# A change to a kernel

A Trainium2 kernel in raw Bass. Each change is traced through the code before it is run; then its result is given, and at the end why.

## The inputs

From the reference program:

~~~python
kernel_name = 'mk_seq_preln_d2_jaxref_r8_e3ba84'
~~~

The reference program's inputs, by name, type and shape:

~~~text
L0_attn_x: float32 [16, 512, 128]
L0_attn_Wq: float32 [128, 128]
L0_attn_bq: float32 [128]
L0_attn_Wk: float32 [128, 128]
L0_attn_bk: float32 [128]
L0_attn_Wv: float32 [128, 128]
L0_attn_bv: float32 [128]
L0_attn_Wo: float32 [128, 128]
L0_attn_bo: float32 [128]
L0_attn_m: float32 [16]
L0_ffn_gate_w: float32 [8, 128]
L0_ffn_gate_bias: float32 [8]
L0_ffn_w1: float32 [8, 128, 128]
L0_ffn_w3: float32 [8, 128, 128]
L0_ffn_w2: float32 [8, 128, 128]
L0_ffn_sw1: float32 [256, 128]
L0_ffn_sw3: float32 [256, 128]
L0_ffn_sw2: float32 [128, 256]
L1_attn_Wq: float32 [128, 128]
L1_attn_Wk: float32 [128, 128]
L1_attn_Wv: float32 [128, 128]
L1_attn_Wo: float32 [128, 128]
L1_ffn_norm_weight: float32 [128]
L1_ffn_router_weight: float32 [16, 128]
L1_ffn_router_bias: float32 [16]
L1_ffn_fc1_weight: float32 [16, 512, 128]
L1_ffn_fc1_bias: float32 [16, 512]
L1_ffn_fc2_weight: float32 [16, 128, 512]
L1_ffn_fc2_bias: float32 [16, 128]
~~~

## The kernel

This version passes the check below. Parts that the changes do not touch are left out, as marked.

~~~python
import numpy as np
import concourse.bass as bass
import concourse.mybir as mybir
from contextlib import ExitStack
F32, BF16, F16, I32, I16 = mybir.dt.float32, mybir.dt.bfloat16, mybir.dt.float16, mybir.dt.int32, mybir.dt.int16
ALU = mybir.AluOpType
ACT = mybir.ActivationFunctionType
X = mybir.AxisListType.X
P = 128
BATCH, SEQ, D = 16, 512, 128
Q = SEQ // P
TOK = BATCH * SEQ
TILES = TOK // P
HEADS, HD = 16, 8
E0, TOPK, SHARED = 8, 2, 2
U0 = E0 + SHARED
E1, FF = 16, 512
# ... lines 18 to 20 left out
EPS = 1e-5
# ... lines 22 to 24 left out
PARTS = 3
# ... lines 26 to 28 left out
FILLS = HEADS // 2 * 5
# ... lines 30 to 32 left out
def build_kernel(nc, a, out):
    ctx = ExitStack()
    with ctx:
        def sb(name, shape, dt=F32):
            return ctx.enter_context(nc.sbuf_tensor(name, shape, dt))
        early = ExitStack()
        def sb1(name, shape, dt=F32):
            return early.enter_context(nc.sbuf_tensor(name, shape, dt))
        def sem(name):
            return ctx.enter_context(nc.semaphore(name))
# ... lines 43 to 47 left out
        facc = ctx.enter_context(nc.psum_tensor("facc", [P, 512], F32))
        ba = [ctx.enter_context(nc.psum_tensor(f"ba{i}", [P, 512], F32)) for i in range(3)]
        bo = ctx.enter_context(nc.psum_tensor("bo", [P, 512], F32))
        ident = sb("ident", [P, P])
# ... lines 52 to 62 left out
        norm_col = sb("norm_col", [P, 1])
# ... lines 64 to 69 left out
        m_b = sb1("m_b", [P, HEADS])
# ... lines 71 to 82 left out
        router_w = sb1("router_w", [P, E1])
# ... lines 84 to 92 left out
        rt = sb1("rt", [P, Q, 2 * HEADS])
        f_n = sb1("f_n", [P, Q, D])
        f_nT = sb1("f_nT", [P, SEQ])
        kvq = sb1("kvq", [P, Q, 3 * D])
        sq = sb1("sq", [P, Q, 2 * D])
        qnT = sb1("qnT", [P, SEQ])
# ... lines 99 to 110 left out
        sil = sb1("sil", [P, 2, SEQ])
        gd = sb1("gd", [P, 2, Q, D])
        hh = sb1("hh", [P, 2, SEQ])
        b_st = sb1("b_st", [P, Q, 6])
        b_mv = sb1("b_mv", [P, Q, 2])
        b_ve = sb1("b_ve", [P, Q])
        b_rs = sb1("b_rs", [P, Q])
        b_n = sb1("b_n", [P, Q, D])
        b_nT = sb1("b_nT", [P, SEQ])
        qkp = sb1("qkp", [P, 2, PARTS, SEQ], BF16)
        qkr = sb1("qkr", [P, 2, SEQ])
        vp = sb1("vp", [P, Q, HEADS, 32])
        QT = sb1("QT", [P, HEADS, SEQ], BF16)
        KT = sb1("KT", [P, HEADS, SEQ], BF16)
        nm = sb1("nm", [P, Q, HEADS])
        nmr = sb1("nmr", [P, Q, HEADS])
        nmp = sb1("nmp", [P, 2, Q, PARTS, HEADS // 2], BF16)
        nmT = sb1("nmT", [PARTS * HEADS // 2, 2, SEQ], BF16)
        probs = sb1("probs", [P, 3, 5, SEQ])
        oT = sb1("oT", [P, SEQ])
# ... lines 131 to 138 stand in the diff
        idx_pc = sb("idx_pc", [P, E1, CC], I32)
        cur = [sb(f"cur{i}", [P, CC], I32) for i in range(4)]
        logits_gj = sb("logits_gj", [P, 8, P])
        gates1 = sb("gates1", [P, TILES, E1])
        gmax = sb("gmax", [P, TILES])
        choice = ExitStack()
        def sb2(name, shape, dt=F32):
            return choice.enter_context(nc.sbuf_tensor(name, shape, dt))
# ... lines 147 to 149 left out
        def sb3(name, shape, dt=F32):
            return search.enter_context(nc.sbuf_tensor(name, shape, dt))
# ... lines 152 to 166 left out
        tile_of = sb2("tile_of", [P, 8, GJ, E1])
# ... lines 168 to 207 left out
        S = {n: sem(n) for n in names}
# ... lines 209 to 214 left out
        first, beside = 3, [4] * (U0 - 2) + [3, 2]
# ... lines 216 to 235 left out
        def _(sp):
# ... lines 237 to 247 left out
            sp.dma_start(norm_col[:], a["L1_ffn_norm_weight"].rearrange("(d o) -> d o", o=1)).then_inc(S["s_wback"], 16)
# ... lines 249 to 251 left out
            sp.dma_start(router_b[:], bcast_rows(a["L1_ffn_router_bias"], E1)).then_inc(S["s_wback"], 16)
            def part_dmas(b):
                for w in range(2):
                    sp.wait_ge(S["s_p3"], 2 * b + w + 1)
                    apart(sp)
                    sp.dma_start(qk_parts[b, w].rearrange("c p t -> p c t")[:, 0:PARTS], qkp[:, w]).then_inc(S["s_qkw"], 16)
                sp.dma_start(qk_parts[b, 1].rearrange("c p t -> p c t")[:, PARTS:], qkp[:, 1, 0:PARTS - 1]).then_inc(S["s_qkw"], 16)
                sp.wait_ge(S["s_qkw"], 48 * b + 48)
                apart(sp)
            def back_dmas(b, half):
                if isinstance(b, int) and b == 0:
                    sp.wait_ge(S["s_pad"], 3)
                else:
                    sp.wait_ge(S["s_st"], FILLS * b - (1 - half) * FILLS // 2)
                    apart(sp)
                heads = slice(half * HEADS // 2, (half + 1) * HEADS // 2)
                for shift in range(PARTS):
                    r = slice(shift * PARTS * HD, (shift + 1) * PARTS * HD)
                    for t, w, part in ((QT, 0, 0), (KT, 1, shift)):
                        rows = qk_parts[b, w, part:part + PARTS].rearrange("c (d h) t -> (c d) h t", h=HEADS)
                        sp.dma_start(t[r, heads], rows[:, heads]).then_inc(S[f"s_qk{half}"], 16)
            def max_dmas(b, half):
                sp.wait_ge(S["s_nmT"], 2 * b + half + 1)
                apart(sp)
                n = HEADS // 2
                for c in range(PARTS):
                    sp.dma_start(QT[MX_ROW + c:MX_ROW + c + 1, half * n:(half + 1) * n], nmT[c * n:(c + 1) * n, half, :])\
                      .then_inc(S[f"s_mx{half}"], 16)
            def row_dmas(b):
                sp.wait_ge(S["s_row"], b + 1)
                apart(sp)
                sp.dma_start(xn_rows[bass.ts(b, SEQ)].rearrange("(q p) c -> p q c", p=P)[:, :, 0:D], row[:]).then_inc(S["s_rowd"], 16)
            def residual_dmas(b):
                sp.wait_ge(S["s_x3"], b + 1)
                apart(sp)
                x3b = x3[:, b * Q:(b + 1) * Q] if isinstance(b, int) else x3[:, bass.ts(b, Q)]
                sp.dma_start(out_rows[bass.ts(b, SEQ)].rearrange("(q p) c -> p q c", p=P), x3b).then_inc(S["s_x3d"], 16)
# ... lines 289 to 293 left out
            def both(step, b):
                step(b, 0)
                step(b, 1)
            load_x(1)
            part_dmas(0)
            both(back_dmas, 0)
            load_x(2)
            both(max_dmas, 0)
            part_dmas(1)
            both(back_dmas, 1)
            with sp.Fori(1, BATCH - 2) as i:
# ... lines 305 to 319 stand in the diff
            residual_dmas(n)
            row_dmas(n)
            sp.wait_ge(S["s_rowd"], 16 * BATCH)
# ... lines 323 to 336 left out
            with sp.Fori(1, E1 // 2) as i:
# ... lines 338 to 341 left out
            sp.wait_ge(S["s_sc"], 16 * CC * E1)
            sp.wait_ge(S["s_x3d"], 16 * BATCH)
        @block.gpsimd
        def _(pool):
# ... lines 346 to 350 left out
            for t in (ident, identb):
# ... lines 352 to 358 left out
            const(pool.affine_select(blockdiag[:], blockdiag[:], [[-HD, HEADS], [0, HD]], ALU.is_ge, 0.0, base=0, channel_multiplier=1))
            const(pool.affine_select(blockdiag[:], blockdiag[:], [[HD, HEADS], [0, HD]], ALU.is_ge, 0.0, base=HD - 1, channel_multiplier=-1))
# ... lines 361 to 365 left out
            def power(dst, src, ready, done, count):
                pool.wait_ge(S[ready], count)
                pool.tensor_tensor(dst, src, mhalf[:, 0:src.shape[-1]], ALU.pow).then_inc(S[done], 1)
            def add_gated(f, e):
                pool.wait_ge(S["s_gd"], ADDED * f + e + 1)
                pool.wait_ge(S["s_x1g"], ADDED * f + e)
# ... lines 372 to 379 stand in the diff
                        pool.wait_ge(S["s_x"], 16 * g + 16)
# ... lines 381 to 388 stand in the diff
                    add_gated(f, E0)
            def y_phase(b, f, r, t):
                if r is not None:
                    power(b_rs[:], b_ve[:], "s_varb", "s_rsb", r + 1)
                if r is not None:
                    for w in range(2):
                        pool.wait_ge(S["s_r1"], 2 * r + w + 1)
                        apart(pool)
# ... lines 397 to 402 stand in the diff
            for m in range(1 - GJ, GJ):
                if m == 1 - GJ:
                    const(pool.memset(same_e[:], 0.0))
                    const(pool.memset(earlier_e[:], 0.0))
                const(pool.affine_select(same_e[:], same_e[:], [[-1, P]], ALU.not_equal, 1.0, base=E1 * m, channel_multiplier=1))
                if m > 0:
                    const(pool.affine_select(earlier_e[:], earlier_e[:], [[-1, P]], ALU.not_equal, 1.0, base=E1 * m, channel_multiplier=1))
            pool.wait_ge(S["s_l1c"], BATCH)
            pool.wait_ge(S["s_rowd"], 16 * BATCH)
# ... lines 412 to 415 left out
            pool.tensor_copy(tile_of[:], tcol[:, :, :, None].to_broadcast([P, 8, GJ, E1])).then_inc(S["s_ec"], 1)
# ... lines 417 to 421 left out
            pool.tensor_tensor(digit_by[:], weight[:, :, None].to_broadcast([P, 8, 3]), sides[:, None, :].to_broadcast([P, 8, 3]), ALU.mult)\
# ... lines 423 to 427 left out
            pool.tensor_scalar(ahead[:, :, 2], weight[:], -3.0, 0.5, ALU.mult, ALU.add).then_inc(S["s_ec"], 1)
# ... lines 429 to 437 left out
            pool.wait_ge(S["s_x3d"], 16 * BATCH)
# ... lines 439 to 461 left out
        def scores(pe, b, n, by_key):
            pair, f = divmod(n, 5)
# ... lines 464 to 495 left out
        def _(pe):
# ... lines 497 to 504 left out
            def f_kvq(f, half):
                pe.wait_ge(S["s_nT1"], f + 1)
                for q in range(2 * half, 2 * half + 2):
                    if q == 0:
                        pe.wait_ge(S["s_hh"], U0 * f)
                    if q == 1:
                        pe.wait_ge(S["s_gd"], ADDED * f)
                    if q == 3:
                        pe.wait_ge(S["s_kvqe"], Q * f + 1)
                    pe.matmul(fa[(q + 1) % 3][:, 0:3 * D], lhsT=f_nT[:, q * P:(q + 1) * P], rhs=w_kvq[:],
                              start=True, stop=True).then_inc(S["s_kvq"], 1)
            def f_kv(f):
# ... lines 517 to 521 left out
                for q in range(Q):
                    last = pe.transpose(fa[0][:, q * P:(q + 1) * P], kvq[:, q, 2 * D:3 * D], ident[:])
                last.then_inc(S["s_qT"], 1)
            def f_kvo(f):
                pe.wait_ge(S["s_kvm"], f + 1)
                pe.matmul(fa[1][:, 0:D], lhsT=kvm[:], rhs=w_o0[:], start=True, stop=True).then_inc(S["s_kvo"], 1)
            def f_out(f):
# ... lines 529 to 533 left out
            def f_turn_x1(f):
                pe.wait_ge(S["s_x1n"], f + 1)
                transposes(fa[0], f_n, "s_T2")
            def f_gate(f):
                pe.wait_ge(S["s_nT2"], f + 1)
                for q in range(Q):
                    last = pe.matmul(fa[1][:, q * E0:(q + 1) * E0], lhsT=f_nT[:, q * P:(q + 1) * P], rhs=gate_w[:], start=True, stop=True)
# ... lines 541 to 552 stand in the diff
                pe.wait_ge(S["s_hh"], U0 * b + e + 1)
                if e == 1:
                    pe.wait_ge(S["s_x2"], b)
                    pe.wait_ge(S["s_vp"], b)
# ... lines 557 to 562 left out
            def r_turn(r):
# ... lines 564 to 567 left out
                transposes(facc, b_n, "s_T3")
            def r_q(r):
                pe.wait_ge(S["s_nT3"], r + 1)
                pe.matmul(facc[:], lhsT=w_qk[:, 0].rearrange("p d h -> p (d h)"), rhs=b_nT[:], start=True, stop=True).then_inc(S["s_q"], 1)
            def r_k(r):
                pe.wait_ge(S["s_r1"], 2 * r + 1)
                pe.matmul(facc[:], lhsT=w_qk[:, 1].rearrange("p d h -> p (d h)"), rhs=b_nT[:], start=True, stop=True).then_inc(S["s_k"], 1)
            def r_v(r):
                pe.wait_ge(S["s_r1"], 2 * r + 2)
                for q in range(Q):
                    last = pe.matmul(facc[:, q * D:(q + 1) * D], lhsT=b_nT[:, q * P:(q + 1) * P], rhs=w_v1[:], start=True, stop=True)
                last.then_inc(S["s_v"], 1)
            def t_turn(t):
                pe.wait_ge(S["s_norm"], 4 * t + 4)
                transposes(bo, ao, "s_aTt")
            def t_out(t):
                pe.wait_ge(S["s_aT"], t + 1)
# ... lines 585 to 605 stand in the diff
                for q in range(Q):
                    last = pe.transpose(bo[:].bitcast(BF16)[0:PARTS * HEADS // 2, q * P:(q + 1) * P],
                                        nmp[:, half, q].rearrange("p c h -> p (c h)"), identb[:])
                last.then_inc(S["s_nmt"], 1)
            def x_phase(f, b, t, g):
                def fill(n):
                    if b is None:
                        return
                    if n == 0:
                        pe.wait_ge(S["s_qk0"], 16 * 2 * PARTS * (b + 1))
                        pe.wait_ge(S["s_exp"], FILLS * b)
                    if n == FILLS // 2:
                        pe.wait_ge(S["s_qk1"], 16 * 2 * PARTS * (b + 1))
                    if n >= 3:
                        pe.wait_ge(S["s_red"], FILLS * b + n - 2)
# ... lines 621 to 624 left out
                if f is not None:
                    up(f, 0)
# ... lines 627 to 632 stand in the diff
                    def next_fill():
                        n = next(fills, None)
# ... lines 635 to 643 left out
                    if t is not None and e in T_STEPS:
                        T_STEPS[e](t)
# ... lines 646 to 648 left out
                if b is not None:
                    turn_maxima(b, 0)
                if f is not None:
                    down(f, U0 - 1)
# ... lines 653 to 671 stand in the diff
                    else:
                        pe.wait_ge(S["s_norm"], 4 * b + k)
                    for blk in range(Q):
# ... lines 675 to 729 stand in the diff
            pe.wait_ge(S["s_gj"], 1)
            for g in range(8):
                last = pe.transpose(fa[g // 4][:, (g % 4) * P:(g % 4 + 1) * P], logits_gj[:, g], ident[:])
# ... lines 733 to 747 left out
            for g in range(8):
                last = pe.transpose(fa[g // 4][:, (g % 4) * P:(g % 4 + 1) * P], place[:, g * P:(g + 1) * P], ident[:])
            last.then_inc(S["s_slT"], 1)
            lists_of = [ba[0], ba[1], ba[2], bo]
            for half in range(2):
                pe.wait_ge(S["s_hot"], half + 1)
                pe.wait_ge(S["s_hot_t"], half + 1)
                for c in range(half * W // 2, (half + 1) * W // 2, 4):
                    last = pe.matmul(lists_of[c // 4 % 4][:, 0:P], lhsT=hot_hi[:, c // 4].rearrange("p h e -> p (h e)"),
                                     rhs=stairs[:, c // 4].rearrange("p w l e -> p (w l e)"),
                                     start=c < E1, stop=c >= W - E1)
            last.then_inc(S["s_list"], 1)
            def pe_turn(e, k):
                pe.wait_ge(S[f"s_got{k}"], 8 * CC * (e - k + 2))
                for c in range(CC):
                    last = pe.transpose(fa[0][:, c * P:(c + 1) * P], got[k][:, c, 0:D], ident[:])
# ... lines 764 to 781 left out
            with pe.Fori(0, E1 // 2 - 1) as i:
                pe_expert(2 * i, 0)
                pe_expert(2 * i + 1, 1)
            pe_expert(E1 - 2, 0)
            pe_expert(E1 - 1, 1, False)
        @block.scalar
        def _(act):
            def copy(dst, src, ready, n, done):
                act.wait_ge(S[ready], n)
                act.activation(dst, src, ACT.Copy).then_inc(S[done], 1)
            act.wait_ge(S["s_wfront"], FW)
            act.activation(inv_scaling[:], m_b[:], ACT.Exp, scale=-1.0).then_inc(S["s_scal"], 1)
# ... lines 794 to 799 stand in the diff
                        act.wait_ge(S["s_hh"], U0 * f + max(e - 1, 0))
                        act.activation(sil[:, e % 2], fa[0][:], ACT.Silu).then_inc(S["s_sil"], 1)
                    if f is not None and e >= 2:
# ... lines 803 to 806 left out
                        for q in range(Q):
                            last = act.activation(gd[:, e % 2, q], down_bank(e - 2)[:, q * D:(q + 1) * D], ACT.Copy, scale=gates[:, q, e - 2:e - 1])
                        last.then_inc(S["s_gd"], 1)
# ... lines 810 to 818 stand in the diff
                    act.wait_ge(S["s_x1g"], ADDED * f + ADDED - 2)
                    copy(gd[:, E0 % 2], down_bank(E0)[:].rearrange("p (q d) -> p q d", q=Q), "s_ym", U0 * f + E0 + 1, "s_gd")
# ... lines 821 to 862 stand in the diff
                if r is not None:
                    act.wait_ge(S["s_pv"], 4 * r)
                    copy(vp[:, :, :, 0:HD], facc[:].rearrange("p (q h d) -> p q h d", q=Q, h=HEADS), "s_v", r + 1, "s_vp")
            looped(act, x_phase, y_phase)
            act.wait_ge(S["s_rowd"], 16 * BATCH)
            act.wait_ge(S["s_g1x"], 1)
            act.activation(gates1[:], gates1[:], ACT.Exp).then_inc(S["s_g1e"], 1)
            for first, data in ((0, high16), (8, low16)):
                for i in range(first, first + 8):
# ... lines 872 to 882 left out
            def turned(e, k):
                act.activation(fb1c[k][:], fb1[:, e], ACT.Copy).then_inc(S["s_bc1"], 1)
                act.wait_ge(S["s_xet"], e + 1)
                act.activation(xe[k][:], fa[0][:], ACT.Copy, scale=norm_col[:]).then_inc(S["s_xe"], 1)
# ... lines 887 to 894 left out
            with act.Fori(0, E1 // 2 - 1) as i:
                act_expert(2 * i, 0)
                act_expert(2 * i + 1, 1)
            act_expert(E1 - 2, 0)
            act_expert(E1 - 1, 1, False)
        @block.vector
        def _(dve):
# ... lines 902 to 904 left out
                def start(self, b):
                    assert self.n in (0, self.per), self.n
                    self.b, self.n = b, 0
# ... lines 908 to 928 left out
            fc, mc, rc, tc = Steps("s_fc", 59), Steps("s_mstep", 6), Steps("s_rstep", 8), Steps("s_tc", 11)
            def stats(step, x, st, mv):
                for q in range(Q):
                    step(dve.bn_stats(st[:, q], x[:, q]), q == Q - 1)
                for q in range(Q):
                    step(dve.bn_aggr(mv[:, q], st[:, q]), q == Q - 1)
            def center(dst, x, mv, rs, done):
                for q in range(Q):
                    last = dve.tensor_scalar(dst(q), x[:, q], mv[:, q, 0:1], rs[:, q:q + 1], ALU.subtract, ALU.mult)
                last.then_inc(S[done], 1)
# ... lines 939 to 941 left out
            dve.memset(vp[:, :, :, HD:HD + 1], 1.0).then_inc(S["s_pad"], 1)
# ... lines 943 to 946 left out
            dve.reciprocal(inv_scaling[:], inv_scaling[:]).then_inc(S["s_scal"], 1)
            dve.wait_ge(S["s_scal"], 4)
            dve.wait_ge(S["s_one"], 1)
            dve.tensor_tensor(kv_scale[:], blockdiag[:], inv_scaling[:, :, None].to_broadcast([P, HEADS, HD]), ALU.mult).then_inc(S["s_scal"], 1)
            dve.wait_ge(S["s_scal"], 5)
            def f_norm(f):
# ... lines 953 to 955 left out
                dve.tensor_scalar(f_ve[:, 0:Q], f_mv[:, :, 1], EPS, None, ALU.add).then_inc(S["s_varf"], 1)
# ... lines 957 to 959 left out
            def f_bias(f, half):
                for q in range(2 * half, 2 * half + 2):
                    dve.wait_ge(S["s_kvq"], Q * f + q + 1)
                    dve.tensor_tensor(kvq[:, q], fa[(q + 1) % 3][:, 0:3 * D], b_kvq[:], ALU.add).then_inc(S["s_kvqe"], 1)
# ... lines 964 to 981 left out
            def f_kvm(f):
                dve.wait_ge(S["s_kvt"], f + 1)
                dve.tensor_tensor(kvm[:], fa[2][:, 0:P], kv_scale[:].rearrange("p h d -> p (h d)"), ALU.mult).then_inc(S["s_kvm"], 1)
            def f_x1(f):
# ... lines 986 to 991 left out
                dve.tensor_scalar(f_ve[:, 0:Q], f_mv[:, :, 1], EPS, None, ALU.add).then_inc(S["s_varf"], 1)
                dve.wait_ge(S["s_rsf"], 2 * f + 2)
                center(lambda q: f_n[:, q], x1, f_mv, f_rs, "s_x1n")
            def f_logits(f):
                dve.wait_ge(S["s_lgm"], f + 1)
                dve.tensor_copy(lg[:], fa[1][:, 0:Q * E0].rearrange("p (q e) -> p q e", q=Q)).then_inc(S["s_lge"], 1)
                dve.wait_ge(S["s_lge"], f + 1)
                fc(dve.tensor_reduce(lm[:], lg[:], X, ALU.max))
                dve.tensor_tensor(lg[:], lg[:], lm[:, :, None].to_broadcast([P, Q, E0]), ALU.subtract).then_inc(S["s_lgx"], 1)
            def f_gates(f):
                dve.wait_ge(S["s_exf"], f + 1)
                bc = lambda t, q: t[:, q, :, None].to_broadcast([P, Q // 2, E0, E0])
                fc.halves(lambda q: dve.tensor_reduce(ls[:, q], sc[:, q], X, ALU.add))
                fc.halves(lambda q: dve.reciprocal(ls[:, q], ls[:, q]))
                fc.halves(lambda q: dve.tensor_tensor(sc[:, q], sc[:, q], ls[:, q, None].to_broadcast([P, Q // 2, E0]), ALU.mult))
                fc.halves(lambda q: dve.tensor_tensor(bs[:, q], sc[:, q], gate_b[:, None, :].to_broadcast([P, Q // 2, E0]), ALU.add))
                others = lambda q: bs[:, q, None, :].to_broadcast([P, Q // 2, E0, E0])
                fc.halves(lambda q: dve.tensor_tensor(eq[:, q], others(q), bc(bs, q), ALU.is_equal))
                fc.halves(lambda q: dve.tensor_tensor(gt[:, q], others(q), bc(bs, q), ALU.is_gt))
            def f_rank(f):
                fc.halves(lambda q: dve.tensor_tensor(eq[:, q], eq[:, q], below[:, None].to_broadcast([P, Q // 2, E0, E0]), ALU.mult))
                fc.halves(lambda q: dve.tensor_tensor(gt[:, q], gt[:, q], eq[:, q], ALU.add))
                fc.halves(lambda q: dve.tensor_reduce(rank[:, q], gt[:, q], X, ALU.add))
                fc.join()
                dve.scalar_tensor_tensor(gates[:], rank[:], TOPK - 0.5, sc[:], ALU.is_lt, ALU.mult).then_inc(S["s_gates"], 1)
            def product(f, e):
# ... lines 1018 to 1020 left out
                dve.tensor_tensor(hh[:, e % 2], sil[:, e % 2], fa[1][:], ALU.mult).then_inc(S["s_hh"], 1)
            def maxima(b, n):
                pair, f = divmod(n, 5)
                h, bank = 2 * pair + (f // 2 if f < 4 else 0), ba[n % 3]
                dve.wait_ge(S["s_S"], FILLS * b + n + 1)
                if f in (0, 2):
                    last = dve.tensor_reduce(nm[:, 3, h:h + 1], bank[:], X, ALU.max, negate=True)
                elif f in (1, 3):
                    dve.tensor_reduce(nm[:, 2, h:h + 1], bank[:, 0:384], X, ALU.max, negate=True)
                    last = dve.tensor_reduce(nm[:, 0, h:h + 1], bank[:, 384:512], X, ALU.max, negate=True)
# ... lines 1031 to 1064 stand in the diff
                    if step == 0:
                        dve.wait_ge(S["s_red"], FILLS * b + (half + 1) * FILLS // 2)
                        mc(dve.tensor_copy(nmp[:, half, :, 0], nm[:, :, heads]), False)
                    elif step == 1:
                        mc.last()
                        mc(dve.tensor_tensor(nmr[:, :, heads], nm[:, :, heads], nmp[:, half, :, 0], ALU.subtract), False)
                    elif step == 2:
# ... lines 1072 to 1074 left out
                        mc.last()
                        dve.tensor_tensor(nmp[:, half, :, 2], nmr[:, :, heads], nmp[:, half, :, 1], ALU.subtract).then_inc(S["s_nmp"], 1)
                if b is not None:
# ... lines 1078 to 1088 stand in the diff
                        f_center(g)
                    if b is not None:
                        for n in fills_of[e]:
# ... lines 1092 to 1099 stand in the diff
                if f is not None:
                    dve.wait_ge(S["s_ym"], U0 * f + U0)
                    dve.wait_ge(S["s_x1g"], ADDED * f + ADDED)
                    dve.tensor_tensor(x3_of(f), facc[:].rearrange("p (q d) -> p q d", q=Q), x1[:], ALU.add).then_inc(S["s_x2"], 1)
            def r_norm(r):
                rc.start(r)
                if isinstance(r, int) and r == 0:
                    dve.wait_ge(S["s_wback"], BW)
                    for w, t in enumerate((w_q1, w_k1)):
                        dve.tensor_copy(w_qk[:, w], t[:].rearrange("p (h d) -> p d h", d=HD)).then_inc(S["s_wqk"], 1)
                dve.wait_ge(S["s_x2"], r + 1)
                apart(dve)
                stats(rc, x3_of(r), b_st, b_mv)
                dve.tensor_scalar(b_ve[:], b_mv[:, :, 1], EPS, None, ALU.add).then_inc(S["s_varb"], 1)
            def r_center(r):
                dve.wait_ge(S["s_rsb"], r + 1)
                center(lambda q: b_n[:, q], x3_of(r), b_mv, b_rs, "s_lnb")
# ... lines 1117 to 1169 stand in the diff
            x_phase(None, None, None, 0)
            y_whole(None, 0, None, None)
            x_phase(0, None, None, 1)
# ... lines 1173 to 1175 left out
            with dve.Fori(1, BATCH - 2) as i:
# ... lines 1177 to 1179 left out
            n = BATCH - 1
# ... lines 1181 to 1187 left out
            dve.wait_ge(S["s_l1c"], BATCH)
            dve.wait_ge(S["s_rowd"], 16 * BATCH)
# ... lines 1190 to 1194 left out
            dve.tensor_tensor(gates1[:], logits_flat[:], gmax[:, :, None].to_broadcast([P, TILES, E1]), ALU.subtract).then_inc(S["s_g1x"], 1)
            ks = Steps("s_keys", 9)
            ks.start(0)
            ks(dve.tensor_reduce(own4[:], ident[:].rearrange("p (h e) -> p e h", e=4), X, ALU.add))
# ... lines 1199 to 1213 left out
            def digits(first, data, key):
                for i in range(8):
                    if i == 0:
                        dve.tensor_copy(cand[:], base3[:]).then_inc(S["s_cand"], 1)
                    else:
                        dve.scalar_tensor_tensor(cand[:], digit_by[:, i - 1], digit[:], base3[:], ALU.mult, ALU.add).then_inc(S["s_cand"], 1)
                    dve.wait_ge(S["s_cand"], first + i + 1)
# ... lines 1221 to 1227 left out
                    dve.wait_ge(S["s_tot"], first + i + 1)
                    sr(dve.scalar_tensor_tensor(okm[:], fa[2][:, 0:3], 0.0, targets[:], ALU.add, ALU.is_ge, accum_out=digit[:]))
                sr(dve.scalar_tensor_tensor(key[:], digit[:], 1.0, key[:], ALU.mult, ALU.add))
            def set_targets():
                dve.tensor_scalar(targets[:, 0:2], ones[:, 0:2], target[:], None, ALU.mult).then_inc(S["s_set"], 1)
                dve.tensor_scalar(targets[:, 2:3], target[:], 2.0, -float(TOK), ALU.mult, ALU.add).then_inc(S["s_set"], 1)
# ... lines 1234 to 1271 left out
            dve.tensor_tensor(place[:], place[:], chosen[:], ALU.mult).then_inc(S["s_rc"], 1)
# ... lines 1273 to 1299 left out
            dve.reciprocal(gsum[:], gsum[:]).then_inc(S["s_gn"], 1)
            dve.wait_ge(S["s_gn"], 1)
            dve.tensor_tensor(gates1[:], gates1[:], gsum[:, :, None].to_broadcast([P, TILES, E1]), ALU.mult).then_inc(S["s_gn"], 1)
            dve.wait_ge(S["s_list"], 1)
            for q, bank in enumerate([ba[0], ba[1], ba[2], bo]):
                dve.tensor_tensor(diag[:, q], bank[:, 0:P].rearrange("p (w l e) -> p w l e", w=2, e=4),
                                  own4[:, None, None, :].to_broadcast([P, 2, 16, 4]), ALU.mult).then_inc(S["s_diag"], 1)
# ... lines 1307 to 1312 left out
            dve.scalar_tensor_tensor(part_sum[:], parts[:, :, 1], float(P), parts[:, :, 0], ALU.mult, ALU.add).then_inc(S["s_found"], 1)
            dve.wait_ge(S["s_found"], 3)
            dve.tensor_tensor(idx[:], part_sum[:], known[:], ALU.add).then_inc(S["s_idx"], 1)
            def dve_expert(e, k, refill=True):
# ... lines 1317 to 1327 left out
                dve.tensor_tensor(contrib[k % 2][:], ysum[k % 2][:], gate[k % 2][:, :, None].to_broadcast([P, CC, D]), ALU.mult).then_inc(S["s_con"], 1)
# ... lines 1329 to 1374 left out
~~~

## The check

Each version is built for the chip and then run in the instruction-level simulator with its race detector on. The run must end, and the outputs must be finite and agree with the reference within bounds. A version can fail by a data race, a semaphore race, a deadlock, NaN or inf, wrong values, a read of memory that it has not written, or a refusal by the build. The simulator fills memory that was never written with NaN and refuses most reads of bytes that still belong to an earlier tile. The race detector takes semaphore waits and drains, with what follows from them, as order. Queue order serves between TensorE's matmuls and transposes, except in the row-tile case below; on another engine it does not order a compute instruction's write after an earlier compute instruction's read, whatever the distance. It also counts as data races, when nothing orders them, two engines on one PSUM bank and 32-partition quadrant, reads included; two matmuls from different row tiles of one tiling mode into one bank and quadrant; and two Pool instructions in which different Q7 cores both read or both write the same 16 partitions, the cores being counted from each operand's start partition. A wait on an engine's compute instruction covers its earlier compute instructions. Most reads of SBUF or PSUM bytes last written under another tensor's name are refused, padding included.

## Change 1, to the kernel above

~~~diff
--- before.py
+++ after.py
@@ -131,8 +131,14 @@
         rden = sb1("rden", [P, Q, 4])
         ao = sb1("ao", [P, Q, D])
         row = sb1("row", [P, Q, D])
-        b_rs2 = sb1("b_rs2", [P, Q])
-        b_sc = sb1("b_sc", [P, Q])
+        t_st = sb1("t_st", [P, Q, 6])
+        t_mv = sb1("t_mv", [P, Q, 2])
+        t_ve = sb1("t_ve", [P, Q])
+        t_rs = sb1("t_rs", [P, Q])
+        t_rs2 = sb1("t_rs2", [P, Q])
+        t_sc = sb1("t_sc", [P, Q])
+        rowT = sb1("rowT", [P, SEQ])
+        warm = sb1("warm", [P, 1])
         early.close()
         W = TOK // 8
         idx = sb("idx", [P, 4, 16], I32)
@@ -305,15 +311,17 @@
                 load_x(i + 2)
                 residual_dmas(i - 1)
                 both(max_dmas, i)
+                part_dmas(i + 1)
+                back_dmas(i + 1, 0)
                 row_dmas(i - 1)
-                part_dmas(i + 1)
-                both(back_dmas, i + 1)
+                back_dmas(i + 1, 1)
             n = BATCH - 1
             residual_dmas(n - 2)
             both(max_dmas, n - 1)
+            part_dmas(n)
+            back_dmas(n, 0)
             row_dmas(n - 2)
-            part_dmas(n)
-            both(back_dmas, n)
+            back_dmas(n, 1)
             residual_dmas(n - 1)
             both(max_dmas, n)
             row_dmas(n - 1)
@@ -372,8 +380,6 @@
                 pool.tensor_tensor(x1[:], x1[:], gd[:, e % 2], ALU.add).then_inc(S["s_x1g"], 1)
             def x_phase(f, b, t, g):
                 for e in range(U0):
-                    if t is not None and e == 5:
-                        power(b_rs[:], b_ve[:], "s_vart", "s_rst", 2 * t + 1)
                     if g is not None and e == 3:
                         power(f_rs[:, 0:Q], f_ve[:, 0:Q], "s_varf", "s_rsf", 2 * g + 1)
                     if g is not None and e == 5:
@@ -381,8 +387,6 @@
                         pool.wait_ge(S["s_wfront"], FW)
                         pool.wait_ge(S["s_x1"], g)
                         pool.tensor_tensor(xres[:], xin[:], b_o0[:, None, :].to_broadcast([P, Q, D]), ALU.add).then_inc(S["s_xres"], 1)
-                    if t is not None and e == 7:
-                        power(b_rs2[:], b_ve[:], "s_vart", "s_rst", 2 * t + 2)
                     if f is not None and e >= 2:
                         add_gated(f, e - 2)
                 if f is not None:
@@ -397,6 +401,9 @@
                         pool.tensor_copy(qkp[:, w, 1], qkr[:, w]).then_inc(S["s_p2"], 1)
                         pool.wait_ge(S["s_p2"], 2 * r + w + 1)
                         pool.tensor_tensor(qkp[:, w, 2], qkr[:, w], qkp[:, w, 1], ALU.subtract).then_inc(S["s_p3"], 1)
+                if t is not None:
+                    power(t_rs[:], t_ve[:], "s_vart", "s_rst", 2 * t + 1)
+                    power(t_rs2[:], t_ve[:], "s_vart", "s_rst", 2 * t + 2)
                 if f is not None:
                     power(f_rs[:, 0:Q], f_ve[:, 0:Q], "s_varf", "s_rsf", 2 * f + 2)
             looped(pool, x_phase, y_phase)
@@ -541,12 +548,14 @@
                 last.then_inc(S["s_lgm"], 1)
             def up(b, e):
                 if e == 0:
-                    pe.wait_ge(S["s_exf"], b + 1)
+                    pe.wait_ge(S["s_nT2"], b + 1)
                 else:
                     pe.wait_ge(S["s_sil"], U0 * b + e)
                 pe.matmul(fa[0][:], lhsT=w1[:, e], rhs=f_nT[:], start=True, stop=True).then_inc(S["s_h1"], 1)
             def up3(b, e):
-                if e > 0:
+                if e == 0:
+                    pe.wait_ge(S["s_lge"], b + 1)
+                else:
                     pe.wait_ge(S["s_hh"], U0 * b + e)
                 pe.matmul(fa[1][:], lhsT=w3[:, e], rhs=f_nT[:], start=True, stop=True).then_inc(S["s_h3"], 1)
             def down(b, e):
@@ -585,21 +594,30 @@
                 for q in range(Q):
                     last = pe.matmul(bo[:, q * D:(q + 1) * D], lhsT=b_nT[:, q * P:(q + 1) * P], rhs=w_o1[:], start=True, stop=True)
                 last.then_inc(S["s_wo"], 1)
-            def t_turn_row(t):
+            def t_turn_row(t, r):
                 pe.wait_ge(S["s_row"], t + 1)
+                if r is not None:
+                    pe.wait_ge(S["s_r1"], 2 * r + 2)
+                else:
+                    pe.wait_ge(S["s_vp"], BATCH)
                 for q in range(Q):
-                    last = pe.transpose(bo[:, q * P:(q + 1) * P], row[:, q, 0:D], ident[:])
+                    last = pe.transpose(facc[:, q * P:(q + 1) * P], row[:, q, 0:D], ident[:])
                 last.then_inc(S["s_T4"], 1)
             def t_router(t):
                 pe.wait_ge(S["s_nT4"], t + 1)
                 for q in range(Q):
-                    last = pe.matmul(bo[:, q * E1:(q + 1) * E1], lhsT=b_nT[:, q * P:(q + 1) * P], rhs=router_w[:], start=True, stop=True)
+                    last = pe.matmul(facc[:, q * E1:(q + 1) * E1], lhsT=rowT[:, q * P:(q + 1) * P], rhs=router_w[:], start=True, stop=True)
                 last.then_inc(S["s_l1"], 1)
-            T_STEPS = {1: t_turn, 2: t_out, 8: t_turn_row, 9: t_router}
+            T_STEPS = {1: t_turn, 2: t_out}
+            def turn_outputs(b, k):
+                pe.wait_ge(S["s_oT"], 4 * b + k + 1)
+                for q in range(Q):
+                    last = pe.transpose(bo[:, q * P:(q + 1) * P], oT[:, q * P:(q + 1) * P], ident[:])
+                last.then_inc(S["s_tr"], 1)
             def turn_maxima(b, half):
                 pe.wait_ge(S["s_nmp"], 2 * b + half + 1)
                 if half == 0:
-                    pe.wait_ge(S["s_l1c"], b)
+                    pe.wait_ge(S["s_x3"], b)
                 else:
                     pe.wait_ge(S["s_nmT"], 2 * b + 1)
                 apart(pe)
@@ -627,6 +645,8 @@
                 fill(1)
                 if f is not None:
                     up3(f, 0)
+                if t is not None:
+                    turn_outputs(t, 3)
                 fill(2)
                 for e in range(U0):
                     fills = iter(fills_of[e])
@@ -653,19 +673,21 @@
                 if g is not None:
                     f_turn_x(g)
             def y_phase(b, f, r, t):
-                def pair_scores(pair, between=None):
-                    if pair == 0:
-                        pe.wait_ge(S["s_mx0"], 16 * PARTS * (b + 1))
-                        pe.wait_ge(S["s_red"], FILLS * (b + 1))
-                    if pair == HEADS // 4:
-                        pe.wait_ge(S["s_mx1"], 16 * PARTS * (b + 1))
-                    for n in range(5 * pair, 5 * pair + 5):
-                        if between and n == 5 * pair + 3:
-                            between()
+                def fills(*ns):
+                    if b is None:
+                        return
+                    for n in ns:
+                        if n == 0:
+                            pe.wait_ge(S["s_mx0"], 16 * PARTS * (b + 1))
+                            pe.wait_ge(S["s_red"], FILLS * (b + 1))
+                        if n == FILLS // 2:
+                            pe.wait_ge(S["s_mx1"], 16 * PARTS * (b + 1))
                         if n >= 3:
                             pe.wait_ge(S["s_exp"], FILLS * b + n - 2)
                         scores(pe, b, n, True)
-                def outputs(k):
+                def outputs(k, *beside):
+                    if b is None:
+                        return
                     pe.wait_ge(S["s_exp"], FILLS * b + 10 * k + 10)
                     if k == 0:
                         pe.wait_ge(S["s_nmT"], 2 * b + 2)
@@ -675,55 +697,58 @@
                         for j in range(4):
                             last = pe.matmul(bo[32 * j:32 * j + 32, blk * P:], lhsT=vp[:, blk, 4 * k + j],
                                              rhs=prob_block(4 * k + j, blk), start=blk == 0, stop=blk == Q - 1)
-                    last.then_inc(S["s_pv"], 1)
-                def turn_outputs(k):
-                    pe.wait_ge(S["s_oT"], 4 * b + k + 1)
-                    for q in range(Q):
-                        last = pe.transpose(bo[:, q * P:(q + 1) * P], oT[:, q * P:(q + 1) * P], ident[:])
-                    last.then_inc(S["s_tr"], 1)
+                        if blk == Q - 1:
+                            last.then_inc(S["s_pv"], 1)
+                        fills(*beside[blk:blk + 1])
                 def if_b(step, *args):
                     if b is not None:
-                        step(*args)
-                def if_f(step):
+                        step(b, *args)
+                def if_f(step, *args):
                     if f is not None:
-                        step(f)
+                        step(f, *args)
                 def if_r(step):
                     if r is not None:
                         step(r)
-                if_b(lambda: turn_maxima(b, 1))
-                if_f(lambda f: f_kvq(f, 0))
-                if b is None:
-                    if_f(lambda f: f_kvq(f, 1))
-                    if_r(r_turn)
-                    if_r(r_q)
-                else:
-                    pair_scores(0, lambda: if_f(lambda f: f_kvq(f, 1)))
-                    if_r(r_turn)
-                    pair_scores(1, lambda: if_r(r_q))
-                    pair_scores(2)
+                def if_t(step, *args):
+                    if t is not None:
+                        step(t, *args)
+                if_f(f_kvq, 0)
+                fills(0, 1, 2)
+                if_f(f_kvq, 1)
+                fills(3, 4)
+                if_b(turn_maxima, 1)
+                if_r(r_turn)
+                fills(5, 6, 7)
+                if_r(r_q)
+                fills(8, 9, 10, 11)
+                outputs(0, 12, 13, 14)
                 if_r(r_k)
-                if b is not None:
-                    outputs(0)
-                    pair_scores(3, lambda: turn_outputs(0))
+                fills(15, 16, 17)
+                if_b(turn_outputs, 0)
+                fills(18, 19)
                 if_f(f_kv)
-                if b is None:
-                    if_f(f_kvo)
-                    if_f(f_out)
-                    if_f(f_turn_x1)
-                else:
-                    pair_scores(4, lambda: if_f(f_kvo))
-                    outputs(1)
-                    if_f(f_out)
-                    pair_scores(5, lambda: turn_outputs(1))
-                    pair_scores(6)
-                    outputs(2)
-                    pair_scores(7, lambda: if_f(f_turn_x1))
-                    turn_outputs(2)
+                fills(20, 21)
+                outputs(1, 22, 23, 24)
+                if_f(f_kvo)
+                if_t(t_turn_row, r)
+                fills(25, 26, 27)
+                if_b(turn_outputs, 1)
+                fills(28, 29)
+                if_f(f_out)
+                fills(30, 31)
+                outputs(2, 32, 33, 34)
+                if_t(t_router)
+                fills(35, 36)
+                if_f(f_turn_x1)
+                fills(37)
+                if_b(turn_outputs, 2)
+                fills(38, 39)
                 if_f(f_gate)
-                if_r(r_v)
-                if b is not None:
-                    outputs(3)
-                    turn_outputs(3)
+                if r is not None:
+                    if t is not None:
+                        pe.wait_ge(S["s_l1c"], t + 1)
+                    r_v(r)
+                outputs(3)
             pe.wait_ge(S["s_wfront"], FW)
             pe.wait_ge(S["s_one"], 1)
             looped(pe, x_phase, y_phase)
@@ -794,6 +819,8 @@
             act.wait_ge(S["s_scal"], 3)
             act.activation(inv_scaling[:], inv_scaling[:], ACT.Exp, scale=-float(np.log(SEQ))).then_inc(S["s_scal"], 1)
             def x_phase(f, b, t, g):
+                if f is not None:
+                    act.activation(warm[:], norm_col[:], ACT.Silu)
                 for e in range(U0):
                     if f is not None:
                         act.wait_ge(S["s_h1"], U0 * f + e + 1)
@@ -810,9 +837,6 @@
                     if t is not None:
                         if e == 1:
                             copy(b_nT[:], bo[:], "s_aTt", t + 1, "s_aT")
-                        if e == 9:
-                            act.wait_ge(S["s_T4"], t + 1)
-                            act.activation(b_nT[:], bo[:], ACT.Copy, scale=norm_col[:]).then_inc(S["s_nT4"], 1)
                 if b is not None:
                     copy(nmT[:, 0], bo[:].bitcast(BF16)[0:PARTS * HEADS // 2, 0:SEQ], "s_nmt", 2 * b + 1, "s_nmT")
                 if f is not None:
@@ -821,42 +845,48 @@
                 if g is not None:
                     copy(f_nT[:], fa[0][:], "s_T1", g + 1, "s_nT1")
             def y_phase(b, f, r, t):
-                def exps(pair):
+                def exps(first, last):
                     if b is None:
                         return
-                    for f_ in range(5):
-                        n = 5 * pair + f_
+                    for n in range(first, last + 1):
+                        pair, f_ = divmod(n, 5)
                         act.wait_ge(S["s_st"], FILLS * b + n + 1)
                         if f_ == 0:
                             act.wait_ge(S["s_pv"], 4 * b + max(pair - 1, 0) // 2)
                         act.activation(probs[:, pair % 3, f_], ba[n % 3][:], ACT.Exp, scale=SCALE).then_inc(S["s_exp"], 1)
                 if b is not None:
+                    act.activation(warm[:], norm_col[:], ACT.Exp, scale=0.0)
+                exps(0, 4)
+                if b is not None:
                     copy(nmT[:, 1], bo[:].bitcast(BF16)[0:PARTS * HEADS // 2, 0:SEQ], "s_nmt", 2 * b + 2, "s_nmT")
-                exps(0)
                 if r is not None:
                     copy(b_nT[:], facc[:], "s_T3", r + 1, "s_nT3")
+                exps(5, 5)
                 if f is not None:
                     act.wait_ge(S["s_kvqe"], Q * f + Q)
                     act.activation(sq[:].rearrange("p q (w d) -> p q w d", w=2), kvq[:].rearrange("p q (w d) -> p q w d", w=3)[:, :, 0:3:2],
                                    ACT.Square).then_inc(S["s_sq"], 1)
-                exps(1)
+                exps(6, 7)
                 if r is not None:
                     act.wait_ge(S["s_qkw"], 48 * r)
                     copy(qkp[:, 0, 0], facc[:], "s_q", r + 1, "s_p1")
-                exps(2)
+                exps(8, 14)
                 if r is not None:
                     copy(qkp[:, 1, 0], facc[:], "s_k", r + 1, "s_p1")
-                exps(3)
+                exps(15, 19)
                 if f is not None:
                     copy(qnT[:], fa[0][:], "s_qT", f + 1, "s_qnT")
-                exps(4)
+                exps(20, 24)
                 if f is not None:
                     copy(kvo[:], fa[1][:, 0:D], "s_kvo", f + 1, "s_kvoc")
-                exps(5)
-                exps(6)
+                exps(25, 26)
+                if t is not None:
+                    act.wait_ge(S["s_T4"], t + 1)
+                    act.activation(rowT[:], facc[:], ACT.Copy, scale=norm_col[:]).then_inc(S["s_nT4"], 1)
+                exps(27, 36)
                 if f is not None:
                     copy(f_nT[:], fa[0][:], "s_T2", f + 1, "s_nT2")
-                exps(7)
+                exps(37, 39)
                 if f is not None:
                     act.wait_ge(S["s_lgx"], f + 1)
                     act.activation(sc[:], lg[:], ACT.Exp).then_inc(S["s_exf"], 1)
@@ -1031,34 +1061,40 @@
                 else:
                     last = dve.tensor_reduce(nm[:, 1, h:h + 2], bank[:].rearrange("p (h k) -> p h k", h=2), X, ALU.max, negate=True)
                 last.then_inc(S["s_red"], 1)
+            def norm(b, k):
+                dve.wait_ge(S["s_tr"], 4 * b + k + 1)
+                o4 = bo[:].rearrange("p (q j r) -> p q j r", q=Q, j=4)
+                dve.reciprocal(rden[:], o4[:, :, :, HD]).then_inc(S["s_rden"], 1)
+                dve.wait_ge(S["s_rden"], 4 * b + k + 1)
+                dve.tensor_tensor(ao[:, :, 4 * k * HD:4 * (k + 1) * HD].rearrange("p q (j d) -> p q j d", d=HD),
+                                  o4[:, :, :, 0:HD], rden[:, :, :, None].to_broadcast([P, Q, 4, HD]), ALU.mult).then_inc(S["s_norm"], 1)
             def x3_of(b):
                 return x3[:, b * Q:(b + 1) * Q] if isinstance(b, int) else x3[:, bass.ts(b, Q)]
             def t_x3(t):
-                tc.start(t)
                 dve.wait_ge(S["s_wo"], t + 1)
                 x3t = x3_of(t)
                 dve.tensor_tensor(x3t, bo[:].rearrange("p (q d) -> p q d", q=Q), x3t, ALU.add).then_inc(S["s_x3"], 1)
             def t_stats(t):
+                tc.start(t)
                 dve.wait_ge(S["s_x3"], t + 1)
                 apart(dve)
-                stats(tc, x3_of(t), b_st, b_mv)
-                dve.tensor_scalar(b_ve[:], b_mv[:, :, 1], EPS, None, ALU.add).then_inc(S["s_vart"], 1)
+                stats(tc, x3_of(t), t_st, t_mv)
+                dve.tensor_scalar(t_ve[:], t_mv[:, :, 1], EPS, None, ALU.add).then_inc(S["s_vart"], 1)
             def t_square(t):
                 dve.wait_ge(S["s_rst"], 2 * t + 1)
-                tc(dve.tensor_tensor(b_ve[:], b_mv[:, :, 1], b_rs[:], ALU.mult))
-                tc(dve.tensor_tensor(b_ve[:], b_ve[:], b_rs[:], ALU.mult))
-                dve.tensor_scalar(b_ve[:], b_ve[:], EPS, None, ALU.add).then_inc(S["s_vart"], 1)
+                tc(dve.tensor_tensor(t_ve[:], t_mv[:, :, 1], t_rs[:], ALU.mult))
+                tc(dve.tensor_tensor(t_ve[:], t_ve[:], t_rs[:], ALU.mult))
+                dve.tensor_scalar(t_ve[:], t_ve[:], EPS, None, ALU.add).then_inc(S["s_vart"], 1)
             def t_row(t):
                 dve.wait_ge(S["s_rst"], 2 * t + 2)
-                tc(dve.tensor_tensor(b_sc[:], b_rs[:], b_rs2[:], ALU.mult))
+                tc(dve.tensor_tensor(t_sc[:], t_rs[:], t_rs2[:], ALU.mult))
                 dve.wait_ge(S["s_rowd"], 16 * t)
-                center(lambda q: row[:, q, 0:D], x3_of(t), b_mv, b_sc, "s_row")
+                center(lambda q: row[:, q, 0:D], x3_of(t), t_mv, t_sc, "s_row")
             def t_logits(t):
                 dve.wait_ge(S["s_l1"], t + 1)
                 lb = logits_flat[:, t * Q:(t + 1) * Q] if isinstance(t, int) else logits_flat[:, bass.ts(t, Q)]
-                dve.tensor_tensor(lb, bo[:, 0:Q * E1].rearrange("p (q e) -> p q e", q=Q),
+                dve.tensor_tensor(lb, facc[:, 0:Q * E1].rearrange("p (q e) -> p q e", q=Q),
                                   router_b[:, None, :].to_broadcast([P, Q, E1]), ALU.add).then_inc(S["s_l1c"], 1)
-            T_STEPS = {3: t_x3, 4: t_stats, 5: t_square, 7: t_row}
             def x_phase(f, b, t, g):
                 def max_parts(half, step):
                     heads = slice(half * HEADS // 2, (half + 1) * HEADS // 2)
@@ -1078,11 +1114,13 @@
                     mc.start(b)
                     for n in range(first):
                         maxima(b, n)
+                if t is not None:
+                    norm(t, 3)
                 for e in range(U0):
                     if f is not None:
                         product(f, e)
-                    if t is not None and e in T_STEPS:
-                        T_STEPS[e](t)
+                    if t is not None and e == 3:
+                        t_x3(t)
                     if g is not None and e == 2:
                         f_norm(g)
                     if g is not None and e == 8:
@@ -1092,8 +1130,6 @@
                             maxima(b, n)
                         if 5 <= e < 9:
                             max_parts(0, e - 5)
-                if t is not None:
-                    t_logits(t)
                 if b is not None:
                     for step in range(4):
                         max_parts(1, step)
@@ -1117,53 +1153,49 @@
             def r_rest(r, w):
                 dve.wait_ge(S["s_p1"], 2 * r + w + 1)
                 dve.tensor_tensor(qkr[:, w], facc[:], qkp[:, w, 0], ALU.subtract).then_inc(S["s_r1"], 1)
-            def y_rest(b, f, norm, outputs, if_f):
-                fc.b = f
-                norm(2)
-                if_f(f_logits)
-                if_f(f_gates)
-                outputs(3)
-                if_f(f_rank)
-                norm(3)
+            def outputs(b, k):
+                dve.wait_ge(S["s_pv"], 4 * b + k + 1)
+                dve.tensor_copy(oT[:], bo[:]).then_inc(S["s_oT"], 1)
             def y_phase(b, f, r, t, rest=False):
-                def outputs(k):
-                    if b is None:
-                        return
-                    dve.wait_ge(S["s_pv"], 4 * b + k + 1)
-                    dve.tensor_copy(oT[:], bo[:]).then_inc(S["s_oT"], 1)
-                def norm(k):
-                    if b is None:
-                        return
-                    dve.wait_ge(S["s_tr"], 4 * b + k + 1)
-                    o4 = bo[:].rearrange("p (q j r) -> p q j r", q=Q, j=4)
-                    dve.reciprocal(rden[:], o4[:, :, :, HD]).then_inc(S["s_rden"], 1)
-                    dve.wait_ge(S["s_rden"], 4 * b + k + 1)
-                    dve.tensor_tensor(ao[:, :, 4 * k * HD:4 * (k + 1) * HD].rearrange("p q (j d) -> p q j d", d=HD),
-                                      o4[:, :, :, 0:HD], rden[:, :, :, None].to_broadcast([P, Q, 4, HD]), ALU.mult).then_inc(S["s_norm"], 1)
-                def if_f(step):
+                def if_b(step, k):
+                    if b is not None:
+                        step(b, k)
+                def if_f(step, *w):
                     if f is not None:
-                        step(f)
+                        step(f, *w)
                 def if_r(step, *w):
                     if r is not None:
                         step(r, *w)
+                def if_t(step):
+                    if t is not None:
+                        step(t)
                 if rest:
-                    y_rest(b, f, norm, outputs, if_f)
+                    fc.b = f
+                    if_b(norm, 2)
+                    if_f(f_logits)
+                    if_f(f_gates)
+                    if_f(f_rank)
+                    if_b(outputs, 3)
                     return
                 if_r(r_norm)
-                if_f(lambda f: f_bias(f, 0))
+                if_f(f_bias, 0)
                 if_r(r_center)
-                if_f(lambda f: f_bias(f, 1))
+                if_f(f_bias, 1)
                 if_f(f_l2)
                 if_r(r_rest, 0)
                 if_f(f_scale)
+                if_b(outputs, 0)
                 if_r(r_rest, 1)
-                outputs(0)
-                norm(0)
+                if_t(t_stats)
+                if_b(norm, 0)
                 if_f(f_kvm)
-                outputs(1)
-                norm(1)
+                if_t(t_square)
+                if_b(outputs, 1)
+                if_t(t_row)
+                if_b(norm, 1)
                 if_f(f_x1)
-                outputs(2)
+                if_b(outputs, 2)
+                if_t(t_logits)
             def y_whole(b, f, r, t):
                 y_phase(b, f, r, t)
                 y_phase(b, f, r, t, True)
~~~

### Trace

1. Diff in order.
 - Allocation: `b_rs2`, `b_sc` go; `t_st`, `t_mv`, `t_ve`, `t_rs`, `t_rs2`, `t_sc`, `rowT`, `warm` come.
 - SP: `row_dmas` moves between the two `back_dmas` halves.
 - Pool: the two `s_vart`/`s_rst` powers move from x_phase to y_phase.
 - PE: `up` e=0 waits `s_nT2` and `up3` e=0 waits `s_lge`. Row transpose and router use `facc`. `turn_outputs(t,3)` moves to x_phase. `turn_maxima` half 0 waits `s_x3`. Fills are spread through y_phase.
 - ACT: two `warm` activations read `norm_col`; `rowT` copy from `facc`; exps regrouped.
 - DVE: `norm(t,3)` in x_phase; t_stats, t_square, t_row, t_logits in y_phase.

2. Space. Growth is about 2.2 KiB per partition, mostly `rowT` at 2048 bytes. The total cannot be formed from the printed lines.

3. SP order. In trip i, `back_dmas(i+1,0)` waits `s_st` 40(i+1)-20, `row_dmas(i-1)` waits `s_row` i, and half 1 waits `s_st` 40(i+1). Can the row wait block PE? `t_row(t)` needs `s_rowd` 16t, supplied by the previous trip's DMA, and PE fills 20 to 39 wait `s_mx1`, which was issued earlier. No cycle.

4. `facc`. Does the transpose overwrite the k projection? `t_turn_row` waits `s_r1` 2r+2, raised by the DVE subtraction that reads `facc` after ACT's `s_p1` copy. `t_router` waits `s_nT4`, so ACT's read is over. `r_v` waits `s_l1c` t+1. With r None the wait is `s_vp` 16. On the last t=15, `s_row` 16 comes from DVE after `t_logits(14)`, and a wait covers earlier instructions. Ordered.

5. `bo`. For t=b-1: `turn_outputs(t,3)` waits `s_oT` 4t+4, then `norm(t,3)` reads, `t_turn` waits `s_norm` 4t+4, ACT copies, `t_out` writes, `t_x3` raises `s_x3` to t+1=b. `turn_maxima(b,0)` waits exactly `s_x3` b. Half 1 waits `s_nmT` 2b+1, and `outputs(0)` waits `s_nmT` 2b+2. Later k wait `s_norm` 4b+k. Each handover is closed.

6. Deadlock walk of y_phase, counts relative to 40b.
 - PE fills 0 to 4 precede `turn_maxima(b,1)`; ACT does exps 0 to 4 before the nmT copy. Fill 4 needs count 2.
 - Fill 11 needs 9 exps, the ninth after ACT's `s_q` copy; `r_q` is issued after fill 7. Available.
 - Fills 12, 13, 14 inside `outputs(0)` need 10, 11, 12; exp 14 has no later `s_pv` wait. Exp 15 needs `s_pv` 4b+1, already issued.
 - Fill 17 needs 15, ACT's exp 14, before its `s_k` wait. Fill 18 needs 16, after `r_k`.
 - Fill 23 needs 21, after `qnT`, whose `f_kv` precedes fill 20.
 - Fill 27 needs 25; ACT's `s_T4` wait follows exp 26 and PE's transpose precedes fill 25.
 - Fill 39 needs 37, exp 36, before the `s_T2` wait.
 DVE reaches `t_row` after `outputs(1)` and PE has issued that before `t_turn_row`. Pool reaches the t powers after the `s_r1` work, and DVE emits `t_stats` after `r_rest(1)`. No cycle.

7. Probabilities. Pair 3 reuses slot 0 after `s_pv` 4b+1, pair 5 reuses slot 2 after 4b+2, pair 7 slot 1 after 4b+3. Pair 6 follows pair 5, so it too is behind `outputs(1)`, the reader of pair 3. Closed.

8. t buffers. tc counts: 8 stats, 2 square, 1 row, giving 11, matching `Steps("s_tc", 11)`. `t_ve` is rewritten by `t_square` only after `s_rst` 2t+1. `row` is rewritten after DVE waited `s_l1`, which follows PE's read, and after `s_rowd` 16t. `rowT` is rewritten after a later `s_T4`, past the previous `t_router`.

9. Weaker waits. `up` e=0 writes `fa[0]`; its last reader is ACT's T2 copy, which raises `s_nT2`. `up3` writes `fa[1]`; its reader `f_logits` raises `s_lge` through the copy. Both suffice.

10. `warm`. Legality: a [P,1] SBUF to SBUF Silu is fine for ScalarE. Who writes `norm_col` before the first read? `sp.dma_start(norm_col[:], ...).then_inc(S["s_wback"], 16)`. The first reader is now `act.activation(warm[:], norm_col[:], ACT.Silu)`, unguarded, at the head of x_phase whenever f is given. The schedule begins x_phase(None,None,None,0), y(None,0,None,None), x_phase(0,None,None,1). So the read comes in the third phase.

11. Does something earlier carry `s_wback` to ACT? ACT itself waits `s_wfront` FW, another semaphore. In y(None,0,None,None) it waits `s_kvqe`, `s_qT`, `s_kvo`, `s_T2`, `s_lgx`, all from the f chain. The printed wait on `s_wback` is `dve.wait_ge(S["s_wback"], BW)` inside `r_norm` under `r == 0`, and r is None there. It also waits `s_x2` 1, the end of MoE for f=0, so it is in a later phase. The old reader, the `s_T4` scaling at t=0, sat far behind it.

12. Could the DMA queue give the order? The Trainium skill's DMA page says completion is not FIFO per issuing engine and that only the full semaphore count shows the data landed. Waiting `s_wfront` `FW` or the first `s_x` count, both for loads issued before `norm_col`'s, says nothing of `norm_col`. Some setup lines are left out and could hold another `s_wback` wait; the printed lines have none. The value is thrown away, so numbers would not suffer, but the access pair stays unordered.

13. The later Exp warm in y_phase with b=0 follows `r_norm(0)` by the chain through `s_T3`, so it is covered. Only the first Silu is exposed.

14. Weighing: bank handovers, counts and the fill schedule hold. The one open place is the first Silu warm reading `norm_col` against its load, on every schedule. The forecast is a data race between that DMA write and the ScalarE read.

Verdict before the run: it fails with a data race (chance of passing: 30 in 100).

### Result

The version failed with a data race.

~~~text
RaceCondition: Single-core race (core 0)
READ(norm_col) without proper synchronization with prior op WRITE(norm_col) that updates s_wback to 16, but this READ only waited on s_wback >= 0. The prior op is SDMA packets on HWDGE queue of SP (qSPDynamicHW) engines 0,1,2,3,4,5,6,7,8,9,10,11,12,13,14,15 (#15 on engine 0).
Prior Instruction I-67 :  SP DMACopy out=[dt.float32@norm_col_set:[[1, 128], [1, 1]]] in=[dt.float32@in_L1_ffn_norm_weight_set:[[1, 128], [1, 1]]] queue=qSPDynamicHW mode=Copy oob_is_err=True cce_op=AluOpType.bypass single_packet=False ant_dge_precooked=True  update:S[s_wback]+=16
Current Instruction I-4255 : ACT Activation out=[dt.float32@warm_set:[[1, 128], [1, 1]]] in=[dt.float32@norm_col_set:[[1, 128], [1, 1]], 0, 1, 0] func=ActivationFunctionType.Silu 
~~~

## Trying a fix

Steps 10 to 12 found it: the message pairs SP's I-67, which writes `norm_col` and raises `s_wback` by 16, with ACT's I-4255, the Silu into `warm`, whose wait on `s_wback` is 0. One repair is to give ScalarE the full `BW` count before that read; the later Exp then follows too.

~~~diff
--- before.py
+++ after.py
@@ -821,4 +821,5 @@
             def x_phase(f, b, t, g):
                 if f is not None:
+                    act.wait_ge(S["s_wback"], BW)
                     act.activation(warm[:], norm_col[:], ACT.Silu)
                 for e in range(U0):
~~~

`BW` is the count `r_norm` awaits before reading loaded weights, so it likely covers every `s_wback` load, `norm_col` included. SP issues these loads before `part_dmas(0)`, so the wait should close no cycle. Repeats in the loop pass at once, as Pool's `s_wfront` wait does. Space and other counts stay unchanged. The remaining risk is a fault hidden behind this early race, perhaps in the moved t steps or on `facc`; the trace's handovers make that less likely. Chance of passing: 84 in 100.

The patched version passed the check.

The run confirms that a wait for `BW` orders the `norm_col` load before the Silu and closes no cycle; the patched version was not run on a chip. The patch cures the fault. It gives up an overlap: the first warm-up Silu, whose result no printed line reads, now waits for every load that `BW` counts. One wait before `looped(act, x_phase, y_phase)` would be another place.

## Why change 1 failed

A read of the destination of a DMA that SP issues needs a wait, direct or through a chain, for a full completion count that shows its data landed. The rule comes from the message and the Trainium skill's DMA page; queue order alone does not serve.

In the passing kernel the t-step scaling with `scale=norm_col[:]` was protected by `r_norm(0)`, then the chain to `s_T4`.

On a chip the race is real but only the checker objects: `warm` has no printed reader, and a stale input would change a discarded value. Not run.

The trace in hindsight. The trace's forecast was right. Steps 10 and 11 decided it and hold: the first Silu comes in the third phase, before `r_norm(0)`. Step 12 rested on left-out setup lines that might have held an `s_wback` wait; the message settles that none stands in ACT's order before the Silu. Step 13 is supported by the printed chain through `s_r1` and `s_k` in an earlier phase (the wait in `r_turn` that would lead to `s_T3` is left out); the message names the Silu, and in the patched version the new wait covers the Exp as well, so that step was not tested alone. Step 2's unformed space total is settled, since the version built. The patched version leaves the `facc` and `bo` handovers and the fill schedule as they were, and its pass settles the doubts of steps 3 to 9 for the simulator.

To carry over. When a change adds an instruction, even a dummy or warm-up one, that reads a tensor filled by a DMA that SP issues, check that this engine has already waited, directly or through a chain, for a full completion count that shows the data of that DMA landed, at the earliest call and not where the old reader stood.
